# A change to a kernel

A Trainium2 kernel in raw Bass. Each change is traced through the code before it is run; then its result is given, and at the end why.

## The inputs

From the reference program:

~~~python
kernel_name = 'mk_seq_postln_d2_jaxref_r4_2f2ebc'
~~~

The reference program's inputs, by name, type and shape:

~~~text
L0_attn_x: float32 [8, 512, 256]
L0_attn_past_kv: float32 [16, 16, 16]
L0_attn_W_qkv: float32 [256, 768]
L0_attn_gn_weight: float32 [16]
L0_attn_gn_bias: float32 [16]
L0_ffn_W_fc: float32 [1024, 256]
L0_ffn_ln_w: float32 [1024]
L0_ffn_ln_b: float32 [1024]
L0_ffn_W_proj: float32 [256, 1024]
L1_attn_Wq: float32 [256, 256]
L1_attn_Wk: float32 [256, 256]
L1_attn_Wv: float32 [256, 256]
L1_attn_lambda_params: float32 [4]
L1_attn_g1: float32 [256]
L1_attn_g2: float32 [16]
L1_attn_g3: float32 [256]
L1_attn_W1: float32 [256, 256]
L1_attn_W2: float32 [256, 256]
L1_ffn_w_router: float32 [256, 8]
L1_ffn_wi: float32 [8, 256, 1024]
L1_ffn_wo: float32 [8, 1024, 256]
~~~

## The kernel

This version passes the check below. Parts that the changes do not touch are left out, as marked.

~~~python
from contextlib import ExitStack
import numpy as np
import concourse.bass as bass
from concourse import mybir
F32 = mybir.dt.float32
F32R = mybir.dt.float32r
BF16 = mybir.dt.bfloat16
I32 = mybir.dt.int32
U32 = mybir.dt.uint32
ALU = mybir.AluOpType
ACT = mybir.ActivationFunctionType
AX = mybir.AxisListType
P = 128
BATCH, SEQ, DIM = 8, 512, 256
# ... lines 15 to 17 left out
KD = DIM // P
HEADS, HD = 16, 16
HPK = P // HD
HID = 1024
NH = HID // P
# ... lines 23 to 29 left out
GROUPS = UNIT // P
HALF = 64
RING = 3
RUN = 4
ROWS4 = DIM // RUN
EXPERTS, CAP, TOPK, MGROUPS = 8, 160, 2, 2
TPG = TILES // MGROUPS
ROWS = MGROUPS * CAP
# ... lines 38 to 40 left out
SPARE = CAP - P
PAIRS = TOPK * TPG
def constant_table(names, of_them):
# ... lines 44 to 61 left out
    parts["first"] = np.tile(EXPERTS - np.arange(EXPERTS), (P, 1))
    parts["firsthalf"] = (p % HD < HD // 2).astype(np.float64)[:, None]
    parts["sums"] = np.stack([(p // 32 % 2 == k) / (32.0 * HID) for k in range(2)], 1)
    parts["rmseps"] = np.full((P, 1), RMS_EPS)
    parts["minushalf"] = np.full((P, HEADS), -0.5)
    parts["slots"] = np.tile(np.arange(CAP) + 1, (P, 1))
# ... lines 68 to 77 left out
LAYER0_CONSTS = ("block", "decay", "qdecay", "kdecay", "tiledecay", "even", "odd")
# ... lines 79 to 81 left out
class Signal:
    def __init__(self, net, ctx, name, head=0):
        self.sem = ctx.enter_context(net.nc.semaphore(name))
        self.head = head
        net.signals.append(self.sem)
        if head:
            net.nc.sync.sem_inc(self.sem, head)
    def after(self, count):
        return count + self.head
class Steps:
    def __init__(self, sem):
        self.sem, self.base, self.k = sem, 0, 0
# ... lines 94 to 102 left out
class Net:
    def __init__(self, nc, ctx, args):
        self.nc, self.args, self.ctx = nc, args, ctx
        self.sb = lambda name, shape, dt=F32: ctx.enter_context(nc.sbuf_tensor(name, shape, dt))
        self.passed = ctx.enter_context(nc.semaphore("passed"))
        self.passed_act = ctx.enter_context(nc.semaphore("passed_act"))
        self.passed_pool = ctx.enter_context(nc.semaphore("passed_pool"))
# ... lines 110 to 128 left out
        self.projections = ExitStack()
        self.room = self.att_res[:, :, :].rearrange("p a d -> p (a d)")
        self.wqkvT = self.room[:, 0:KD * 3 * DIM].rearrange("p (k n) -> p k n", k=KD)
        self.layer0 = ExitStack()
        early = lambda name, shape, dt=F32: self.layer0.enter_context(nc.sbuf_tensor(name, shape, dt))
# ... lines 134 to 136 left out
        self.wfcT = early("wfcT", [P, KD, HID], F32R)
# ... lines 138 to 140 left out
        self.signals = []
        self.par_in, self.g_in, self.wr_in = (Signal(self, ctx, n) for n in ("par_in", "g_in", "wr_in"))
        self.signals = []
        self.gnw, self.gnb = early("gnw", [P, KD]), early("gnb", [P, KD])
        self.w0_in, self.gn_in = Signal(self, ctx, "w0_in"), Signal(self, ctx, "gn_in")
        self.u0, self.u1 = early("u0", [P, DIM]), early("u1", [P, DIM])
def retention(net, ctx):
    nc, a = net.nc, net.args
    def sb(name, shape, dt=F32):
        return ctx.enter_context(nc.sbuf_tensor("r_" + name, shape, dt))
# ... lines 151 to 157 stand in the diff
    rT, yT, square = sb("rT", [P, KD, SEQ]), sb("yT", [P, KD, SEQ]), sb("square", [P, P])
    xin = [sb(f"xin{i}", [P, DIM]) for i in range(4)]
    two = range(2)
# ... lines 161 to 191 left out
    xT_ready = sig("xT_ready")
# ... lines 193 to 216 left out
    mv_ready = sig("mv_ready")
    rstd_ready = sig("rstd_ready")
# ... lines 219 to 225 stand in the diff
        with sp.Fori(0, BATCH) as b:
            for t in range(TPB):
# ... lines 228 to 232 left out
    def _(pool):
# ... lines 234 to 272 left out
    def _(act):
        def turn(b, t):
            act.wait_ge(x_turned.sem, x_turned.after(b * TPB + t + 1))
            nc.scalar.activation(xT[t % 2][:, :, :], pX.rearrange("p (k t) -> p k t", k=KD), ACT.Copy)\
                .then_inc(xT_ready.sem, 1)
        def take(b, t):
# ... lines 279 to 281 left out
            nc.scalar.activation(qT[t][:, :, :], pQ, ACT.Copy).then_inc(q_copied.sem, 1)
            nc.scalar.activation(qEO[t][:, :, 0, :], pQ, ACT.Copy, scale=net.table["even"])
            nc.scalar.activation(qEO[t][:, :, 1, :], pQ, ACT.Copy, scale=net.table["odd"])
            heads = pV.rearrange("p (g two e) -> p g two e", two=2, e=HD)
            for odd, half in enumerate((vE, vO)):
                nc.scalar.activation(half[t][:, :].rearrange("p (g two e) -> p g two e", two=2, e=HD)[:, :, odd, :],
                                     heads[:, :, odd, :], ACT.Copy)
            nc.scalar.activation(v[t][:, :], pV, ACT.Copy).then_inc(qv_taken.sem, 1)
        def result(b, t):
# ... lines 291 to 295 left out
            for k in range(KD):
                nc.scalar.activation(rT[:, k, t * P:(t + 1) * P], pR[:, k, :], ACT.Copy, accum_out=gst[:, 0, t, k:k + 1])
# ... lines 298 to 310 left out
        def batch(b, before):
# ... lines 312 to 314 left out
            for t in range(TPB):
# ... lines 316 to 319 left out
                if t == 1 and before:
# ... lines 321 to 323 left out
                elif before:
# ... lines 325 to 332 left out
    def _(pe):
        pe.wait_ge(w_in.sem, w_in.after(32))
        def turn(b, t):
            i = b * TPB + t
            pe.wait_ge(x_in[t].sem, x_in[t].after((b + 1) * 16))
            if t:
                pe.wait_ge(xT_ready.sem, xT_ready.after(i))
# ... lines 340 to 346 left out
        def project(b, t):
            i = b * TPB + t
            first = isinstance(b, int) and t == 0
            pe.wait_ge(xT_ready.sem, xT_ready.after(i + 1))
            if not first:
# ... lines 352 to 359 left out
            if not first:
# ... lines 361 to 367 left out
        def scores(b, t, before):
# ... lines 369 to 372 left out
            if before and t in (0, TPB - 1):
# ... lines 374 to 387 left out
        def carry_in(b, t, turned):
            i = b * TPB + t
            pe.wait_ge(xT_ready.sem, xT_ready.after(turned))
# ... lines 391 to 394 left out
            for half in range(KD):
                pe.matmul(pR[:, half, :], pkv[:, half, :], qT[t][:, half, :],
                          start=(half == 0), stop=False, skip_group_check=True)
            if t:
                pe.wait_ge(state_ready.sem, state_ready.after(b * (TPB - 1) + t))
                pe.wait_ge(qS_ready.sem, qS_ready.after(i + 1))
                for half in range(KD):
                    pe.matmul(pR[:, half, :], state[t % 2][:, half, :], qS[t][:, half, :],
                              start=False, stop=False, skip_group_check=True)
        def mix(b, t):
            i = b * TPB + t
            pe.wait_ge(s_taken.sem, s_taken.after(4 * i + 4))
            for g in range(4):
                half = g // 2
                for r in range(4):
                    rows = slice(32 * r, 32 * r + 32)
                    cols = slice(half * P + 32 * r, half * P + 32 * r + 32)
                    mm = pe.matmul(pR[rows, half, :], (vE, vO)[g % 2][t][:, cols], prob[t % 2][:, r, g, :],
                                   start=False, stop=(g == 3), skip_group_check=True)
# ... lines 414 to 436 left out
        def batch(b, before):
# ... lines 438 to 440 left out
            for t in range(TPB):
# ... lines 442 to 445 left out
                if t == 1 and before:
                    totals(b - 1)
                last = (b, t - 1) if t else (b - 1, TPB - 1) if before else None
                if last:
                    carry_in(*last, b * TPB + min(t + 3, TPB))
                scores(b, t, before)
# ... lines 452 to 456 left out
                if t >= 2 and before:
# ... lines 458 to 468 left out
    def _(dve):
        steps = Steps(dve_step.sem)
        dve.wait_ge(w_in.sem, w_in.after(32))
# ... lines 472 to 517 left out
        def group_var(b):
# ... lines 519 to 526 left out
            dve.tensor_tensor(var, ex2, var, ALU.subtract).then_inc(gvar_ready.sem, 1)
        def group_affine(b):
# ... lines 529 to 536 left out
            dve.tensor_tensor(shift, gnb[:, :], tmp, ALU.subtract).then_inc(affine.sem, 1)
# ... lines 538 to 549 left out
        def norm_rows(b, t):
            i = b * TPB + t
            dve.wait_ge(rstd_ready.sem, rstd_ready.after(i + 1))
            dve.tensor_scalar(flat(i), y1[t][:, :], mv[:, t, 0:1], rstd[:, t:t + 1], ALU.subtract, ALU.mult)
        def batch(b, before):
            take(b, 0)
            for t in range(TPB):
                if t + 1 < TPB:
                    take(b, t + 1)
                if t == 1 and before:
                    group_var(b - 1)
                decay(b, t)
                if t == 1 and before:
# ... lines 563 to 566 left out
                if t >= 2 and before:
# ... lines 568 to 571 left out
            if before:
# ... lines 573 to 585 left out
def rstd_of(pool, steps, out, var, eps, net, scale=1.0):
# ... lines 587 to 602 left out
class Phase:
    def __init__(self, net, ctx, prefix):
        self.net, self.ctx, self.prefix = net, ctx, prefix
    def sb(self, name, shape, dt=F32):
        return self.ctx.enter_context(self.net.nc.sbuf_tensor(f"{self.prefix}_{name}", shape, dt))
# ... lines 608 to 614 stand in the diff
    raw_fc = ph.sb("raw_fc", [P, NH, DIM])
    raw_pj = ph.sb("raw_pj", [P, KD, HID])
# ... lines 617 to 628 left out
    sums, total, quant, turned, taken, step = (ph.sig(n) for n in ("sums", "total", "quant", "turned", "taken", "step"))
    banks = []
    for n in range(5):
        dst = net.wqkvT[:, :, n * DIM:(n + 1) * DIM] if n < 3 else (net.w1T, net.w2T)[n - 3][:, :, :]
        banks.append(([(sq[n], m, k) for k in range(KD) for m in range(KD)], dst))
    SQUARES = len(banks)
    for k in range(KD):
        for c in range(0, NH, 4):
            banks.append(([(raw_fc, c + j, k) for j in range(4)], net.wfcT[:, k, c * P:(c + 4) * P]))
    for c in range(0, NH, 2):
        banks.append(([(raw_pj, m, c + j) for j in range(2) for m in range(KD)],
# ... lines 640 to 646 left out
    nc.all_engine_barrier()
    block = ctx.enter_context(nc.Block())
    @block.sync
    def _(sp):
# ... lines 651 to 653 left out
        for n, name in ((1, "Wk"), (2, "Wv")):
            rows = a["L1_attn_" + name].rearrange("(a i b) n -> i a b n" if n < 2 else "(b a i) n -> i a b n", i=RUN, a=HEADS // RUN)
            for i in range(RUN):
                first = i % 2 * ROWS4
                sp.dma_start(sq[n][first:first + ROWS4, i // 2, :], rows[i]).then_inc(sq_in.sem, 16)
# ... lines 659 to 679 left out
    def _(act):
        for n in range(SQUARES):
            dst = banks[n][1]
            act.wait_ge(turned.sem, turned.after(n + 1))
            nc.scalar.activation(dst, shaped(bank_of(n), dst), ACT.Copy).then_inc(taken_act.sem, 1)
    @block.vector
    def _(dve):
        steps = Steps(step.sem)
# ... lines 688 to 694 left out
        n = float(HID * DIM)
# ... lines 696 to 701 left out
        for j, raw in enumerate((raw_fc, raw_pj)):
            flat = raw[:, :, :].rearrange("p c n -> p (c n)")
# ... lines 704 to 708 left out
        for n in range(SQUARES, len(banks)):
            dst = banks[n][1]
            dve.wait_ge(turned.sem, turned.after(n + 1))
# ... lines 712 to 723 left out
    def _(pe):
# ... lines 725 to 727 left out
        for n, (blocks, _) in enumerate(banks):
# ... lines 729 to 738 left out
            for j, (src, row, col) in enumerate(blocks):
                mm = pe.transpose(bank_of(n)[:, j, :], src[:, row, col * P:(col + 1) * P], net.table["ident"])
            mm.then_inc(turned.sem, 1)
# ... lines 742 to 746 left out
def ternary_ffn(net, ctx):
    nc = net.nc
    ph = Phase(net, ctx, "f")
    two, four = range(2), range(4)
# ... lines 751 to 763 left out
    turned, xh_ready, xl_ready = (ph.sig(n) for n in ("turned", "xh_ready", "xl_ready"))
    up_made, gelued, high, split, squared = ph.sig("up_made"), ph.sig("gelued", 2), ph.sig("high"), ph.sig("split", NH), ph.sig("squared")
    down_made, y_taken = ph.sig("down_made", 4), ph.sig("y_taken", 2 * TPB)
    summed, sums_kept, sums_made, sums_taken = ph.sig("summed", 2), ph.sig("sums_kept"), ph.sig("sums_made"), ph.sig("sums_taken")
# ... lines 768 to 774 stand in the diff
        sp.wait_ge(zero_ready.sem, zero_ready.after(1))
        y_rows = net.y_dram.rearrange("(q a p) d -> q p a d", p=P, q=4)
# ... lines 777 to 781 left out
    def _(pe):
        def turn(b, k):
# ... lines 784 to 786 left out
            mm.then_inc(turned.sem, 1)
# ... lines 788 to 797 left out
        def down(b, c):
# ... lines 799 to 802 left out
            for t in range(TPB):
                out, cols = pY[b % 2][t // 2][:, t % 2, :], slice(t * P, (t + 1) * P)
                pe.matmul(out, gh[c % 4][:, cols], net.wpjT[:, c, :], start=(c == 0 and t % 2 == 0), stop=False, skip_group_check=True)
                mm = pe.matmul(out, gl[c % 4][:, cols], net.wpjT[:, c, :], start=False, stop=(c == NH - 1), skip_group_check=True)
# ... lines 807 to 840 left out
    def _(act):
        def take(b, k):
            act.wait_ge(turned.sem, turned.after(2 * b + k + 1))
            nc.scalar.activation(xh[b % 2][:, k, :], pX[:, :], ACT.Copy).then_inc(xh_ready.sem, 1)
# ... lines 845 to 850 left out
        def high_part(b, c):
# ... lines 852 to 854 left out
            nc.scalar.activation(gh[c % 4][:, :], g[c][:, :], ACT.Copy, scale=net.lnw[:, c:c + 1]).then_inc(high.sem, 1)
        def square(b, c):
            nc.scalar.activation(gg[c][:, :], g[c][:, :], ACT.Square).then_inc(squared.sem, 1)
        def keep_sums(b):
            act.wait_ge(summed.sem, summed.after(2 * b + 2))
            nc.scalar.activation(strips[:, :], pS[:, :], ACT.Copy).then_inc(sums_kept.sem, 1)
# ... lines 861 to 876 left out
    def _(pool):
# ... lines 878 to 895 left out
    def _(dve):
        steps = Steps(step.sem)
        dve.memset(zero_row[:, :], 0.0).then_inc(zero_ready.sem, 1)
        def low(b, k):
            dve.wait_ge(xh_ready.sem, xh_ready.after(2 * b + k + 1))
            dve.tensor_tensor(xl[b % 2][:, k, :], pX[:, :], xh[b % 2][:, k, :], ALU.subtract).then_inc(xl_ready.sem, 1)
        def low_part(b, c):
            n = NH * b + c
            dve.wait_ge(high.sem, high.after(n + 1))
            dve.wait_ge(down_made.sem, down_made.after(n + 1 - 4))
            dve.scalar_tensor_tensor(out=gl[c % 4][:, :], in0=g[c][:, :], scalar=net.lnw[:, c:c + 1], in1=gh[c % 4][:, :],
                                     op0=ALU.mult, op1=ALU.subtract).then_inc(split.sem, 1)
# ... lines 908 to 911 left out
        def moments(b):
# ... lines 913 to 919 left out
            dve.tensor_tensor(var[:, :], both[:, :, 1], var[:, :], ALU.subtract).then_inc(var_ready.sem, 1)
# ... lines 921 to 941 left out
        def norm(b):
            dve.wait_ge(yrs_ready.sem, yrs_ready.after(b + 1))
            for t in range(TPB):
                ins = dve.tensor_scalar(net.x_res[:, b * TPB + t, :], y[:, t, :], ymv[:, t, 0:1], yrs[:, t:t + 1], ALU.subtract, ALU.mult)
            ins.then_inc(steps.sem, 1)
            dve.wait_ge(steps.sem, steps.done(1))
        for k in range(KD):
            low(0, k)
        for b in range(BATCH + 1):
            for c in range(NH):
# ... lines 952 to 957 left out
                if b + 1 < BATCH and c in (3, 6):
                    low(b + 1, (c - 3) // 3)
# ... lines 960 to 968 left out
def attention_inputs(net, ctx):
    nc, a = net.nc, net.args
    ph = Phase(net, ctx, "q")
    two = range(2)
    held = lambda name, shape, dt=F32: net.projections.enter_context(nc.sbuf_tensor(name, shape, dt))
    net.ring = [held(f"t_ring{i}", [P, GROUPS * HEADS // RUN, HALF * RUN]) for i in range(RING)]
    net.q = [held(f"t_q{i}", [P, HEADS, HALF]) for i in two]
    own, net.signals = net.signals, []
    net.ring_zeroed = Signal(net, net.projections, "ring_zeroed")
    net.ring_in = [Signal(net, net.projections, f"ring_in{i}") for i in range(RING)]
    net.q_in = [Signal(net, net.projections, f"q_in{i}") for i in two]
    net.signals = own
# ... lines 981 to 991 left out
    pX = [ph.ps(f"pX{k}", [P, SEQ]) for k in range(KD)]
# ... lines 993 to 1006 stand in the diff
        for b in range(BATCH):
# ... lines 1008 to 1028 left out
    def _(act):
        def take(b, p):
            act.wait_ge(turned.sem, turned.after(b + 1))
            for k in range(KD):
                ins = nc.scalar.activation(xT[p][:, k, :], pX[k][:, :], ACT.Copy, scale=g1[:, k:k + 1])
            ins.then_inc(xT_ready.sem, 1)
        def body(b, p, before, behind):
# ... lines 1036 to 1040 left out
            if behind:
                take(b + 1, 1 - p)
        def clear(r, quarter):
            dst = net.ring[r][:, :, :].rearrange("p c n -> p (c n)")
            n = dst.shape[1] // 4
            nc.scalar.activation(dst[:, quarter * n:(quarter + 1) * n], nothing[:, :].broadcast_to([P, n]), ACT.Copy)\
# ... lines 1047 to 1060 left out
    def _(pe):
        def front(b, p):
            pe.wait_ge(xn_ready.sem, xn_ready.after(b + 1))
            if not (isinstance(b, int) and b == 0):
                pe.wait_ge(xT_ready.sem, xT_ready.after(b))
# ... lines 1066 to 1068 left out
            mm.then_inc(turned.sem, 1)
        def body(b, p, before, behind):
            pe.wait_ge(xT_ready.sem, xT_ready.after(b + 1))
            for n in range(ITEMS):
# ... lines 1073 to 1081 left out
                if n == 3 and behind:
# ... lines 1083 to 1086 left out
    def _(dve):
        steps = Steps(step.sem)
# ... lines 1089 to 1091 left out
        def norm(b, p):
            if not isinstance(b, int) or b >= 2:
                dve.wait_ge(turned.sem, turned.after(b - 1))
# ... lines 1095 to 1097 left out
            ins.then_inc(xn_ready.sem, 1)
        def body(b, p, before, behind):
            if behind:
                norm(b + 1, 1 - p)
            for n in range(ITEMS):
# ... lines 1103 to 1111 left out
                if n < 2:
                    ins = dve.tensor_scalar(res_q[:, n, :], rl[n % 2][:, :], 1.0, qscale[:, :], ALU.subtract, ALU.mult)
                for half in two if n >= 2 else ():
                    dst = res[n // KD][0:ROWS4, :, n % KD * 2 + half]
                    rows = slice(half * ROWS4, (half + 1) * ROWS4)
                    if n < 4:
                        ins = dve.tensor_scalar(dst, rl[n % 2][rows, :], 1.0, None, ALU.subtract)
# ... lines 1119 to 1124 left out
        dve.tensor_tensor(lmb[:, 0:1], lmb[:, 2:3], lmb[:, 3:4], ALU.subtract).then_inc(steps.sem, 1)
# ... lines 1126 to 1130 left out
        dve.tensor_tensor(lmb[:, 1:2], lmb[:, 1:2], lmb[:, 0:1], ALU.subtract).then_inc(steps.sem, 1)
# ... lines 1132 to 1135 left out
def load_queries(net, sp, m):
    for j in range(GROUPS):
        first = (m // 2 * GROUPS + j) * P + m % 2 * HALF
        src = net.q_dram.rearrange("(h e) t -> e h t", e=HD)[:, :, first:first + HALF]
        sp.dma_start(net.q[m % 2][j * HD:(j + 1) * HD, :, :], src).then_inc(net.q_in[m % 2].sem, 16)
def load_diagonal(net, sp, part, m, i):
    runs = HEADS // RUN
    for j in range(GROUPS):
        first = ((m // 2 * GROUPS + j) * P + m % 2 * HALF) * RUN
        src = net.kv_dram[part].rearrange("(a p) t -> p a t", p=HD)[:, :, first:first + HALF * RUN]
        sp.dma_start(net.ring[i % RING][j * HD:(j + 1) * HD, j * runs:(j + 1) * runs, :], src).then_inc(net.ring_in[i % RING].sem, 16)
# ... lines 1147 to 1150 left out
def per_token_attention(net, ctx):
    nc, a = net.nc, net.args
    ph = Phase(net, ctx, "t")
    two = range(2)
# ... lines 1155 to 1171 left out
        ph.sig(n, 4) for n in ("a_made", "a_taken", "t_made", "t_taken", "o_made", "o_taken", "u_made", "u_taken"))
    w_made, w_squared, w_scaled, summed = (ph.sig(n, 2) for n in ("w_made", "w_squared", "w_scaled", "summed"))
# ... lines 1174 to 1180 stand in the diff
        for m in range(1, CHUNKS):
            if m >= 2:
# ... lines 1183 to 1189 left out
    def _(pe):
# ... lines 1191 to 1253 left out
    def _(act):
        def take_scores(n):
            act.wait_ge(a_made.sem, a_made.after(n + 1))
            act.wait_ge(t_made.sem, t_made.after(n - 1))
            nc.scalar.activation(sc[n % 2][:, :, :], pA[n % 2][:, :, :], ACT.Copy).then_inc(a_taken.sem, 1)
        def take_mixes(n):
            act.wait_ge(o_made.sem, o_made.after(n + 1))
            act.wait_ge(u_made.sem, u_made.after(n - 1))
            nc.scalar.activation(mx[n % 2][:, :, :], pO[n % 2][:, :, :], ACT.Copy).then_inc(o_taken.sem, 1)
# ... lines 1263 to 1269 left out
        def square_rows(u, first):
            act.wait_ge(scaled.sem, scaled.after(u + 1))
            for j in range(first, first + 2):
# ... lines 1273 to 1276 left out
            if first + 2 == GROUPS:
# ... lines 1278 to 1294 left out
    def _(dve):
        steps = Steps(step.sem)
# ... lines 1297 to 1372 left out
def attention_mlp_and_route(net, ctx):
    nc, a = net.nc, net.args
    ph = Phase(net, ctx, "m")
    net.wi = [net.sb(f"wi{i}", [P, KD, HID]) for i in range(2)]
    net.wo = [net.sb(f"wo{i}", [P, NH, DIM]) for i in range(2)]
    own, net.signals = net.signals, []
# ... lines 1379 to 1384 stand in the diff
    ac = ph.sb("ac", [P, TPB, DIM])
    aT = ph.sb("aT", [P, KD, SEQ])
# ... lines 1387 to 1397 left out
    copied, turned, aT_ready = (ph.sig(n) for n in ("copied", "turned", "aT_ready"))
    h_made, gelued, y_made, y_taken = ph.sig("h_made"), ph.sig("gelued"), ph.sig("y_made", 2), ph.sig("y_taken", 2)
    s_ready, mv_ready, yrs_ready, xn_ready = (ph.sig(n) for n in ("s_ready", "mv_ready", "yrs_ready", "xn_ready"))
    z_turned, xT_ready, l_made, l_taken = ph.sig("z_turned", 2), ph.sig("xT_ready", 1), ph.sig("l_made", 1), ph.sig("l_taken", 1)
    step, pool_step = ph.sig("step"), ph.sig("pool_step")
    lg = net.lg
    pr, s8, tmp = ph.sb("pr", [P, TILES, EXPERTS]), ph.sb("s8", [P, TILES, EXPERTS]), ph.sb("tmp", [P, TILES, EXPERTS])
    m1 = ph.sb("m1", [P, TILES])
# ... lines 1406 to 1412 stand in the diff
    route, route_in = ph.sb("route", [P, CONSTS.shape[1] - KEPT]), ph.sig("route_in")
    slots, sources = (route[:, at - KEPT:at - KEPT + n] for at, n in (WHERE["slots"], WHERE["sources"]))
    pI = [pZ, pX[:, 0, :]]
    shifted, exped, mask_ready, p_made, p_taken = (ph.sig(n) for n in ("shifted", "exped", "mask_ready", "p_made", "p_taken"))
    given_ready, hot_ready, ids_made, x_id_ready = (ph.sig(n) for n in ("given_ready", "hot_ready", "ids_made", "x_id_ready"))
    x_kept, x_out, tables_ready = ph.sig("x_kept"), ph.sig("x_out"), ph.sig("tables_ready")
    GB = BATCH // MGROUPS
    def all_batches(eng, body, steps=None, per=0):
        body(0, False, True)
        with eng.Fori(1, GB) as b:
# ... lines 1423 to 1425 left out
            if steps:
# ... lines 1427 to 1434 stand in the diff
            load_expert(net, sp, e, e)
# ... lines 1436 to 1442 left out
    def _(pool):
# ... lines 1444 to 1449 left out
        def body(b, before, behind):
            pool.wait_ge(mv_ready.sem, mv_ready.after(b + 1))
            rstd_of(pool, steps, yrs[:, :], ymv[:, :, 1], LN_EPS, net).then_inc(yrs_ready.sem, 1)
            if behind:
# ... lines 1454 to 1465 left out
    def _(pe):
        pe.wait_ge(net.wr_in.sem, net.wr_in.after(16))
        pe.wait_ge(tables_ready.sem, tables_ready.after(2))
        def turn(b):
# ... lines 1470 to 1475 left out
            mm.then_inc(turned.sem, 1)
# ... lines 1477 to 1493 left out
        def turn_x(b, k):
            if k == 0:
                pe.wait_ge(xn_ready.sem, xn_ready.after(b + 1))
            pe.wait_ge(xT_ready.sem, xT_ready.after(2 * b + k))
# ... lines 1498 to 1500 left out
        def logits(b):
            pe.wait_ge(xT_ready.sem, xT_ready.after(2 * b + 2))
# ... lines 1503 to 1509 left out
        def count(g, kept):
# ... lines 1511 to 1513 left out
            pe.matmul(pC, tri[:, :], chosen.rearrange("p n e -> p (n e)"), start=True, stop=False, skip_group_check=True)
            for n in range(PAIRS - 1):
                behind = PAIRS - 1 - n
                mm = pe.matmul(pC[:, (n + 1) * EXPERTS:], ones[:, :], chosen[:, n:n + 1, :].broadcast_to([P, behind, EXPERTS]),
                               start=False, stop=(behind == 1), skip_group_check=True)
            mm.then_inc(p_made.sem, 1)
        def ids(g):
            if g == 0:
                pe.wait_ge(xT_ready.sem, xT_ready.after(2 * BATCH))
            pe.wait_ge(given_ready.sem, given_ready.after(g + 1))
            for n in range(PAIRS):
# ... lines 1525 to 1532 stand in the diff
                turn_x(b - 1, 0)
            if behind:
                turn(b + 1)
            down(b)
            if before:
                turn_x(b - 1, 1)
            if behind:
                up(b + 1)
            if before:
# ... lines 1542 to 1554 left out
    def _(act):
        def copy(b):
            act.sem_inc(net.passed_act, 1)
            for t in range(TPB):
                att = net.att_res[:, bass.ds(b * TPB + t, 1), :].rearrange("p a d -> p (a d)")
                ins = nc.scalar.activation(ac[:, t, :], att, ACT.Copy)
            ins.then_inc(copied.sem, 1)
        def take(b):
            act.wait_ge(turned.sem, turned.after(b + 1))
            nc.scalar.activation(aT[:, :, :], pX[:, :, :], ACT.Copy).then_inc(aT_ready.sem, 1)
# ... lines 1565 to 1570 left out
        def take_x(b, k):
            act.wait_ge(z_turned.sem, z_turned.after(2 * b + k + 1))
            act.wait_ge(l_made.sem, l_made.after(b))
            nc.scalar.activation(xT[:, k, :], pZ[:, :], ACT.Copy).then_inc(xT_ready.sem, 1)
# ... lines 1575 to 1578 left out
        def body(b, before, behind):
            if behind:
                copy(b + 1)
            if before:
                take_x(b - 1, 0)
            if behind:
                take(b + 1)
            if before:
                take_x(b - 1, 1)
            if behind:
# ... lines 1589 to 1593 left out
        gelu(0)
        all_batches(act, body)
# ... lines 1596 to 1601 stand in the diff
        def rows(b):
            dve.wait_ge(s_ready.sem, s_ready.after(b + 1))
# ... lines 1604 to 1616 left out
        def norm(b):
            dve.wait_ge(yrs_ready.sem, yrs_ready.after(b + 1))
            dve.wait_ge(z_turned.sem, z_turned.after(2 * b))
            for t in range(TPB):
                ins = dve.tensor_scalar(xn[:, t, :], y[:, t, :], ymv[:, t, 0:1], yrs[:, t:t + 1], ALU.subtract, ALU.mult)
            ins.then_inc(xn_ready.sem, 1)
            for t in range(TPB):
                ins = dve.tensor_scalar(tile_of(net, b * TPB + t), y[:, t, :], ymv[:, t, 0:1], yrs[:, t:t + 1], ALU.subtract, ALU.mult)
# ... lines 1625 to 1629 left out
        def choose(g):
# ... lines 1631 to 1637 left out
            dve.tensor_tensor(lgg, lgg, each(m1g), ALU.subtract).then_inc(shifted.sem, 1)
# ... lines 1639 to 1645 left out
            first = net.table["first"].rearrange("p (a e) -> p a e", a=1).broadcast_to([P, TPG, EXPERTS])
            for k in range(TOPK):
# ... lines 1648 to 1650 left out
                dve.tensor_tensor(s8g, prg, each(gate), ALU.is_equal).then_inc(steps.sem, 1)
                dve.wait_ge(steps.sem, steps.done(1))
                dve.tensor_tensor(s8g, s8g, first, ALU.mult).then_inc(steps.sem, 1)
# ... lines 1654 to 1656 left out
                dve.tensor_tensor(chosen, s8g, each(m1g), ALU.is_equal).then_inc(steps.sem, 1)
# ... lines 1658 to 1662 left out
        def give(g):
            chosen = mask[:, g, :, :, :].rearrange("p k t (a e) -> p (k t) a e", a=1).broadcast_to([P, PAIRS, 3, EXPERTS])
            what = sources[:, g * PAIRS * 3:(g + 1) * PAIRS * 3].rearrange("p (n v a) -> p n v a", v=3, a=1)
            dve.wait_ge(mask_ready.sem, mask_ready.after(g + 1))
            dve.tensor_tensor(given[:, g, :, :, :], chosen, what.broadcast_to([P, PAIRS, 3, EXPERTS]), ALU.mult).then_inc(given_ready.sem, 1)
        def place(g):
            dve.wait_ge(p_made.sem, p_made.after(g + 1))
            dve.tensor_tensor(pos[:, :, :].rearrange("p n e -> p (n e)"), pC, mask[:, g, :, :, :].rearrange("p k t e -> p (k t e)"), ALU.mult)\
                .then_inc(p_taken.sem, 1)
            dve.wait_ge(p_taken.sem, p_taken.after(g + 1))
# ... lines 1673 to 1682 stand in the diff
            mine = slice(g * SPARE, (g + 1) * SPARE)
            each = [(pI[g][:, 24 * i:24 * i + 24].rearrange("p (v e) -> p e v", v=3), i) for i in two]
# ... lines 1685 to 1698 left out
        def body(b, before, behind):
            rows(b)
            norm(b)
            if before:
# ... lines 1703 to 1715 left out
        give(1)
        keep_ids(0)
# ... lines 1718 to 1723 stand in the diff
    sp.dma_start(net.wo[p][:, :, :], a["L1_ffn_wo"][bass.ds(e, 1), :, :].rearrange("a (k p) n -> p (a k) n", p=P)).then_inc(net.w_in[p].sem, 16)
def fetch_rows(net, pool, e, r):
# ... lines 1726 to 1729 left out
def experts(net, ctx):
    nc = net.nc
# ... lines 1732 to 1739 stand in the diff
    yo = [ph.sb(f"yo{i}", [P, 3, DIM]) for i in two]
    pX = [ph.ps(f"pX{k}", [P, ROWS]) for k in range(KD)]
    pH = [ph.ps(f"pH{i}", [P, ROWS]) for i in range(4)]
    pD = [ph.ps(f"pD{i}", [P, DIM]) for i in two]
# ... lines 1744 to 1750 stand in the diff
    def in_pairs(eng, body, steps=None, per=0):
        with eng.Fori(0, EXPERTS // 2 - 1) as i:
# ... lines 1753 to 1755 left out
                body(2 * i + p, p, True)
            if steps:
# ... lines 1758 to 1764 stand in the diff
        for e in range(2, EXPERTS):
            sp.wait_ge(d_made.sem, d_made.after(3 * (e - 1)))
            load_expert(net, sp, e, e % 2)
    @block.gpsimd
    def _(pool):
# ... lines 1770 to 1778 left out
        for e in range(EXPERTS):
            if e + 2 < EXPERTS:
                pool.wait_ge(turned.sem, turned.after(e + 1))
# ... lines 1782 to 1791 left out
    def _(pe):
        def front(e, p):
# ... lines 1794 to 1796 left out
            for k in range(KD):
                for r, (r0, n) in enumerate(RTILES):
                    mm = pe.transpose(pX[k][:, r0:r0 + n], xr[p][0:n, r, k * P:(k + 1) * P], net.table["ident"][0:n, 0:n])
            mm.then_inc(turned.sem, 1)
        def body(e, p, behind):
            pe.wait_ge(wi_split.sem, wi_split.after(e + 1))
            pe.wait_ge(x_split.sem, x_split.after(e + 1))
            for c in range(NH):
                if later(e, 1) or c >= 4:
                    pe.wait_ge(h_split.sem, h_split.after(NH * e + c - 3))
                terms = [(w, x, k) for w, x in ((wih, xh), (wih, xl), (wil, xh)) for k in range(KD)]
                for j, (w, x, k) in enumerate(terms):
                    mm = pe.matmul(pH[c % 4][:, :], w[:, k, c * P:(c + 1) * P], x[p][:, k, :], start=(j == 0), stop=(j == len(terms) - 1))
                mm.then_inc(h_made.sem, 1)
            if behind:
                front(e + 1, 1 - p)
            pe.wait_ge(wo_split.sem, wo_split.after(e + 1))
            pe.wait_ge(h_split.sem, h_split.after(NH * (e + 1)))
            for r, (c0, n) in enumerate(DTILES):
                if r == 2:
                    pe.wait_ge(d_act.sem, d_act.after(2 * e + 1))
                elif later(e, 1):
# ... lines 1819 to 1822 left out
                terms = [(h, w, c) for h, w in ((hh, woh), (hh, wol), (hl, woh)) for c in range(NH)]
                for j, (h, w, c) in enumerate(terms):
                    mm = pe.matmul(pD[r % 2][0:n, :], h[:, c, c0:c0 + n], w[:, c, :], start=(j == 0), stop=(j == len(terms) - 1))
                mm.then_inc(d_made.sem, 1)
        front(0, 0)
        in_pairs(pe, body)
    @block.scalar
    def _(act):
        def wi_part(e, p):
            act.wait_ge(w_in[p].sem, w_in[p].after(16 * (e - p) + 32))
            if later(e, 1):
                act.wait_ge(h_made.sem, h_made.after(NH * e))
            nc.scalar.activation(wih[:, :, :], wi[p][:, :, :], ACT.Copy).then_inc(wi_high.sem, 1)
        def wo_part(e, p):
            if later(e, 1):
                act.wait_ge(d_made.sem, d_made.after(3 * e))
            nc.scalar.activation(woh[:, :, :], wo[p][:, :, :], ACT.Copy).then_inc(wo_high.sem, 1)
        def body(e, p, behind):
# ... lines 1841 to 1845 left out
            if behind:
                wi_part(e + 1, 1 - p)
            act.wait_ge(yo_free.sem, yo_free.after(e + 1 - 2))
            for r in (0, 2):
                n = DTILES[r][1]
                act.wait_ge(d_made.sem, d_made.after(3 * e + r + 1))
# ... lines 1852 to 1859 stand in the diff
        def wi_part(e, p):
            dve.wait_ge(wi_high.sem, wi_high.after(e + 1))
            dve.tensor_tensor(wil[:, :, :], wi[p][:, :, :], wih[:, :, :], ALU.subtract).then_inc(wi_split.sem, 1)
        def wo_part(e, p):
            dve.wait_ge(wo_high.sem, wo_high.after(e + 1))
            dve.tensor_tensor(wol[:, :, :], wo[p][:, :, :], woh[:, :, :], ALU.subtract).then_inc(wo_split.sem, 1)
        def front(e, p):
            dve.wait_ge(turned.sem, turned.after(e + 1))
            for k in range(KD):
                ins = dve.tensor_copy(xh[p][:, k, :], pX[k][:, :])
            ins.then_inc(step.sem, 1)
            dve.wait_ge(step.sem, step.after(e + 1))
            for k in range(KD):
                ins = dve.tensor_tensor(xl[p][:, k, :], pX[k][:, :], xh[p][:, k, :], ALU.subtract)
            ins.then_inc(x_split.sem, 1)
        def body(e, p, behind):
            for c in range(NH):
                dve.wait_ge(h_high.sem, h_high.after(NH * e + c + 1))
                dve.scalar_tensor_tensor(out=hl[:, c, :], in0=pH[c % 4][:, :], scalar=0.0, in1=hh[:, c, :],
                                         op0=ALU.max, op1=ALU.subtract).then_inc(h_split.sem, 1)
                if c == 3 and later(e, 1):
                    wo_part(e, p)
            if behind:
                front(e + 1, 1 - p)
                wi_part(e + 1, 1 - p)
# ... lines 1885 to 1892 stand in the diff
    nc = net.nc
    ph = Phase(net, ctx, "c")
# ... lines 1895 to 1899 left out
    stored = [ph.sig(f"stored{i}") for i in range(2)]
    ya_used, ymv_ready, yrs_ready, normed, step, pool_step = (
# ... lines 1902 to 1908 stand in the diff
        steps = Steps(pool_step.sem)
        for b in range(BATCH):
# ... lines 1911 to 1913 left out
    def _(dve):
        steps = Steps(step.sem)
# ... lines 1916 to 1935 left out
        def norm_rows(b):
# ... lines 1937 to 1939 left out
            for t in range(TPB):
                ins = dve.tensor_scalar(yo[b % 2][:, t, :], y[b % 2][:, t, :], ymv[b % 2][:, t, 0:1], yrs[b % 2][:, t, :], ALU.subtract, ALU.mult)
# ... lines 1942 to 1948 left out
    def _(sp):
# ... lines 1950 to 1960 left out
        for st in stored:
# ... lines 1962 to 1981 stand in the diff
            with ExitStack() as ctx:
                done = ctx.enter_context(nc.semaphore("shown"))
                block = ctx.enter_context(nc.Block())
                src = net.att_res if shown == "att" else net.x_res
                @block.sync
                def _(sp):
# ... lines 1988 to 2003 left out
~~~

## The check

Each version is built for the chip and then run in the instruction-level simulator with its race detector on. The run must end, and the outputs must be finite and agree with the reference within bounds. A version can fail by a data race, a semaphore race, a deadlock, NaN or inf, wrong values, a read of memory that it has not written, or a refusal by the build. The simulator fills memory that was never written with NaN and refuses most reads of bytes that still belong to an earlier tile.

## Change 1, to the kernel above

~~~diff
--- before.py
+++ after.py
@@ -151,7 +151,7 @@
     def ps(name, shape):
         return ctx.enter_context(nc.psum_tensor("r_" + name, shape, F32))
     def sig(name, head=0):
-        return Signal(net, ctx, "r_" + name, head)
+        return Signal(net, net.short, "r_" + name, head)
     w, pkv_raw, w_in = net.w, net.pkv_raw, net.w0_in
     pkv = sb("pkv", [P, KD, P])
     gnw, gnb, gn_in = net.gnw, net.gnb, net.gn_in
@@ -219,7 +219,6 @@
     pool_step = sig("pool_step")
     dve_step = sig("dve_step")
     x_rows = a["L0_attn_x"].rearrange("b (t p) d -> (b t) p d", p=P)
-    nc.all_engine_barrier()
     block = ctx.enter_context(nc.Block())
     @block.sync
     def _(sp):
@@ -608,7 +607,7 @@
     def ps(self, name, shape):
         return self.ctx.enter_context(self.net.nc.psum_tensor(f"{self.prefix}_{name}", shape, F32))
     def sig(self, name, head=0):
-        return Signal(self.net, self.ctx, f"{self.prefix}_{name}", head)
+        return Signal(self.net, self.net.short, f"{self.prefix}_{name}", head)
 def prepare(net, ctx):
     nc, a = net.nc, net.args
     ph = Phase(net, ctx, "w")
@@ -768,7 +767,6 @@
     var_ready, rs_ready, rows_ready, yrs_ready = (ph.sig(n) for n in ("var_ready", "rs_ready", "rows_ready", "yrs_ready"))
     q_rs_ready = ph.sig("q_rs_ready", 1)
     step, pool_step = ph.sig("step"), ph.sig("pool_step")
-    nc.all_engine_barrier()
     block = ctx.enter_context(nc.Block())
     @block.sync
     def _(sp):
@@ -993,14 +991,13 @@
     pE = [ph.ps(f"pE{i}", [P, SEQ]) for i in range(4)]
     pV = [ph.ps(f"pV{i}", [P, SEQ]) for i in two]
     lam_ready, exp_lam = (ph.sig(n) for n in ("lam_ready", "exp_lam"))
-    xn_ready, turned, xT_ready = (ph.sig(n, 1) for n in ("xn_ready", "turned", "xT_ready"))
+    xn_ready, turned, xT_ready = (ph.sig(n) for n in ("xn_ready", "turned", "xT_ready"))
     e_made, e_taken, v_made = ph.sig("e_made"), ph.sig("e_taken", 4), ph.sig("v_made")
     item_ready = ph.sig("item_ready", 6)
     stored = [ph.sig(f"stored{n}", 16) for n in range(3)]
     step, nothing_ready = ph.sig("step"), ph.sig("nothing_ready")
     nothing = ph.sb("nothing", [P, 1])
     ITEMS = 3 * KD
-    nc.all_engine_barrier()
     block = ctx.enter_context(nc.Block())
     @block.sync
     def _(sp):
@@ -1174,7 +1171,6 @@
     root_ready, scaled, es_ready, er_ready, done = (ph.sig(n) for n in ("root_ready", "scaled", "es_ready", "er_ready", "done"))
     row_squared, step = ph.sig("row_squared"), ph.sig("step")
     att = net.att_res
-    nc.all_engine_barrier()
     block = ctx.enter_context(nc.Block())
     @block.sync
     def _(sp):
@@ -1379,6 +1375,10 @@
     net.w_in = [Signal(net, net.ctx, f"w_in{i}") for i in range(2)]
     net.xr = [net.sb(f"xr{i}", [P, 3, DIM]) for i in range(2)]
     net.x_in = [Signal(net, net.ctx, f"x_in{i}") for i in range(2)]
+    net.wih, net.wil = (net.sb(n, [P, KD, HID], F32R) for n in ("wih", "wil"))
+    net.woh, net.wol = (net.sb(n, [P, NH, DIM], F32R) for n in ("woh", "wol"))
+    net.wi_high, net.wi_split, net.wo_high, net.wo_split = (
+        Signal(net, net.ctx, n) for n in ("wi_high", "wi_split", "wo_high", "wo_split"))
     net.signals = own
     two = range(2)
     wr = net.wr
@@ -1406,7 +1406,7 @@
     big = [P, MGROUPS, TOPK, TPG, EXPERTS]
     mask, pos = ph.sb("mask", big, BF16), ph.sb("pos", [P, PAIRS, EXPERTS])
     posk = ph.sb("posk", [P, MGROUPS, PAIRS])
-    hot = [ph.sb(f"hot{g}", [P, PAIRS, CAP], BF16) for g in two]
+    hot = ph.sb("hot", [P, PAIRS, CAP], BF16)
     given = ph.sb("given", [P, MGROUPS, PAIRS, 3, EXPERTS], BF16)
     tri, ones = ph.sb("tri", [P, P], BF16), ph.sb("ones", [P, P], BF16)
     idf = ph.sb("idf", [P, 2, 2, EXPERTS])
@@ -1427,8 +1427,7 @@
                 steps.leave(GB - 1)
         for b in range(GB, BATCH):
             body(b, True, b < BATCH - 1)
-    nc.all_engine_barrier()
-    block = ctx.enter_context(nc.Block())
+    block = ctx.enter_context(nc.Block(no_gpsimd_drain=True))
     @block.sync
     def _(sp):
         for e in range(2):
@@ -1525,8 +1524,8 @@
                 if n % 8 == 0:
                     pe.wait_ge(hot_ready.sem, hot_ready.after(4 * g + n // 8 + 1))
                 what = given[:, g, n, :, :].rearrange("p v e -> p (v e)")
-                pe.matmul(pI[g][:, 0:24], hot[g][:, n, 0:P], what, start=(n == 0), stop=(n == PAIRS - 1), skip_group_check=True)
-                mm = pe.matmul(pI[g][:, 24:48], hot[g][:, n, SPARE:CAP], what, start=False, stop=(n == PAIRS - 1), skip_group_check=True)
+                pe.matmul(pI[g][:, 0:24], hot[:, n, 0:P], what, start=(n == 0), stop=(n == PAIRS - 1), skip_group_check=True)
+                mm = pe.matmul(pI[g][:, 24:48], hot[:, n, SPARE:CAP], what, start=False, stop=(n == PAIRS - 1), skip_group_check=True)
             mm.then_inc(ids_made.sem, 1)
         def body(b, before, behind):
             if before:
@@ -1596,6 +1595,9 @@
         take_x(BATCH - 1, 0)
         take_x(BATCH - 1, 1)
         exp(1)
+        act.wait_ge(net.w_in[0].sem, net.w_in[0].after(32))
+        nc.scalar.activation(net.wih[:, :, :], net.wi[0][:, :, :], ACT.Copy).then_inc(net.wi_high.sem, 1)
+        nc.scalar.activation(net.woh[:, :, :], net.wo[0][:, :, :], ACT.Copy).then_inc(net.wo_high.sem, 1)
     @block.vector
     def _(dve):
         steps = Steps(step.sem)
@@ -1673,10 +1675,12 @@
             dve.tensor_reduce(posk[:, g, :], pos[:, :, :], AX.X, ALU.add).then_inc(steps.sem, 1)
             dve.wait_ge(steps.sem, steps.done(1))
         def one_hot(g):
+            if g:
+                dve.wait_ge(ids_made.sem, ids_made.after(g))
             numbers = slots.rearrange("p (a c) -> p a c", a=1).broadcast_to([P, 8, CAP])
             for q in range(4):
                 places = posk[:, g, 8 * q:8 * q + 8].rearrange("p (n a) -> p n a", a=1).broadcast_to([P, 8, CAP])
-                dve.tensor_tensor(hot[g][:, 8 * q:8 * q + 8, :], numbers, places, ALU.is_equal).then_inc(hot_ready.sem, 1)
+                dve.tensor_tensor(hot[:, 8 * q:8 * q + 8, :], numbers, places, ALU.is_equal).then_inc(hot_ready.sem, 1)
         def keep_ids(g):
             dve.wait_ge(ids_made.sem, ids_made.after(g + 1))
             last = slice(P - SPARE, P)
@@ -1718,6 +1722,10 @@
         place(1)
         one_hot(1)
         keep_ids(1)
+        dve.wait_ge(net.wi_high.sem, net.wi_high.after(1))
+        dve.tensor_tensor(net.wil[:, :, :], net.wi[0][:, :, :], net.wih[:, :, :], ALU.subtract).then_inc(net.wi_split.sem, 1)
+        dve.wait_ge(net.wo_high.sem, net.wo_high.after(1))
+        dve.tensor_tensor(net.wol[:, :, :], net.wo[0][:, :, :], net.woh[:, :, :], ALU.subtract).then_inc(net.wo_split.sem, 1)
 def load_expert(net, sp, e, p):
     a = net.args
     sp.dma_start(net.wi[p][:, :, :], a["L1_ffn_wi"][bass.ds(e, 1), :, :].rearrange("a (k p) n -> p (a k) n", p=P)).then_inc(net.w_in[p].sem, 16)
@@ -1732,8 +1740,7 @@
     ph = Phase(net, ctx, "e")
     two = range(2)
     wi, wo, w_in = net.wi, net.wo, net.w_in
-    wih, wil = (ph.sb(n, [P, KD, HID], F32R) for n in ("wih", "wil"))
-    woh, wol = (ph.sb(n, [P, NH, DIM], F32R) for n in ("woh", "wol"))
+    wih, wil, woh, wol = net.wih, net.wil, net.woh, net.wol
     xr, x_in = net.xr, net.x_in
     xh, xl = ([ph.sb(f"{n}{i}", [P, KD, ROWS], F32R) for i in two] for n in ("xh", "xl"))
     hh, hl = (ph.sb(n, [P, NH, ROWS], F32R) for n in ("hh", "hl"))
@@ -1744,7 +1751,8 @@
     stored, yo_free = [ph.sig(f"stored{i}") for i in two], ph.sig("yo_free", 2)
     turned, x_split, h_made, h_high, h_split, d_made, d_act, d_dve = (
         ph.sig(n, 3) for n in ("turned", "x_split", "h_made", "h_high", "h_split", "d_made", "d_act", "d_dve"))
-    wi_high, wi_split, wo_high, wo_split, step = (ph.sig(n) for n in ("wi_high", "wi_split", "wo_high", "wo_split", "step"))
+    wi_high, wi_split, wo_high, wo_split = net.wi_high, net.wi_split, net.wo_high, net.wo_split
+    step = ph.sig("step")
     DTILES = RTILES
     def later(i, n):
         return not isinstance(i, int) or i >= n
@@ -1758,7 +1766,6 @@
                 steps.leave(EXPERTS // 2 - 1)
         body(EXPERTS - 2, 0, True)
         body(EXPERTS - 1, 1, False)
-    nc.all_engine_barrier()
     block = ctx.enter_context(nc.Block())
     @block.sync
     def _(sp):
@@ -1852,8 +1859,6 @@
                 nc.scalar.activation(yo[p][0:n, r, :], pD[0][0:n, :], ACT.Copy).then_inc(d_act.sem, 1)
             if behind:
                 wo_part(e + 1, 1 - p)
-        wi_part(0, 0)
-        wo_part(0, 0)
         in_pairs(act, body)
     @block.vector
     def _(dve):
@@ -1885,8 +1890,6 @@
             dve.wait_ge(yo_free.sem, yo_free.after(e + 1 - 2))
             dve.wait_ge(d_made.sem, d_made.after(3 * e + 2))
             dve.tensor_copy(yo[p][:, 1, :], pD[1][:, :]).then_inc(d_dve.sem, 1)
-        wi_part(0, 0)
-        wo_part(0, 0)
         front(0, 0)
         in_pairs(dve, body)
 def combine(net, ctx):
@@ -1902,7 +1905,6 @@
         ph.sig(n) for n in ("ya_used", "ymv_ready", "yrs_ready", "normed", "step", "pool_step"))
     out_rows = net.out.rearrange("b (t p) d -> b p t d", p=P)
     y_rows = net.y_dram.rearrange("(k b t p) d -> k b p t d", k=TOPK, b=BATCH, p=P)
-    nc.all_engine_barrier()
     block = ctx.enter_context(nc.Block())
     @block.gpsimd
     def _(pool):
@@ -1962,20 +1964,32 @@
             sp.wait_ge(st.sem, st.after(16 * BATCH // 2))
 PHASES = [prepare, retention, ternary_ffn, attention_inputs, per_token_attention, attention_mlp_and_route, experts, combine]
 FINAL = True
+def neighbours(numbers):
+    runs = []
+    for n in sorted(numbers):
+        if runs and runs[-1][1] == n:
+            runs[-1][1] = n + 1
+        else:
+            runs.append([n, n + 1])
+    return runs
 def program(nc, args, out, phases=len(PHASES), shown=False):
     with ExitStack() as whole:
         net = Net(nc, whole, args)
         net.out = out
+        before = ExitStack()
         for phase in PHASES[:phases]:
-            net.signals = []
+            net.signals, net.short = [], ExitStack()
             with ExitStack() as ctx:
                 phase(net, ctx)
             if phase is ternary_ffn:
                 net.layer0.close()
             if phase is per_token_attention:
                 net.projections.close()
-            for sem in net.signals:
-                nc.sync.sem_clear(sem)
+            before.close()
+            before = net.short
+            for first, behind in neighbours(sem.num for sem in net.signals):
+                nc.sync.sem_clear(range(first, behind))
+        before.close()
         net.layer0.close()
         net.projections.close()
         if shown:
~~~

### Trace

1. Hunks in order.
- `sig` in `retention` and `Phase.sig`: semaphores are entered on `net.short`, not on `ctx`.
- Seven `nc.all_engine_barrier()` calls go (retention, ternary, attention inputs, per token, route, experts, combine). The text of `prepare` is not altered.
- Attention inputs: `xn_ready`, `turned`, `xT_ready` lose their head of 1.
- Route: `wih/wil/woh/wol` and four signals move to `net`; `hot` becomes one buffer; the block takes `no_gpsimd_drain=True`; PE and DVE index the single `hot`; ACT and DVE gain the split of expert 0.
- Experts: aliases replace allocations, and the two pairs of `wi_part(0, 0)`, `wo_part(0, 0)` go.
- `program`: range clears, and a phase's semaphores are freed one phase later.

2. Single `hot`. Its writer is `one_hot(g)` and its reader is PE `ids(g)`. Could `one_hot(1)` overwrite rows still streaming for g=0? It now begins with `dve.wait_ge(ids_made.sem, ids_made.after(g))`, value 1. `ids_made` is raised by the last matmul of `ids(0)`, n=31. The Trainium skill's tensor engine page says MATMULs start and complete in program order, so that increment covers all 64 reads. PE `ids(1)` waits `hot_ready.after(4 * g + n // 8 + 1)` = 5, 6, 7, 8, and the four writes of g=1 give exactly those values. Could the new wait deadlock? `ids(0)` needs `given_ready` 1 and `hot_ready` 1..4, and `keep_ids(0)`, printed before `place(1)`, already waits for `ids_made` 1. The wait adds no new edge.

3. Expert 0 split, ACT side. `act.wait_ge(net.w_in[0].sem, net.w_in[0].after(32))`: `load_expert(net, sp, 0, 0)` in the same block raises `w_in[0]` by 16 for wi and 16 for wo, so 32 means both have landed. ACT then writes `wih` and `woh`, raising `wi_high` and `wo_high` to 1. The operands are fp32 in SBUF in and F32R in SBUF out, the forms that the removed calls used. `wil` and `wol` on DVE wait for those values of 1, subtract, and raise the split signals to 1. Every byte is written before it is read.

4. Counts on entering experts. The four signals are created while `net.signals` is the throwaway list and before `net.signals = own`, so the phase end does not clear them. PE `body(0)` waits `wi_split.after(1)` and `wo_split.after(1)`, already 1. ACT `wi_part(1, 1)` waits `w_in[1]` for 32 and `h_made.after(8)`, so `wih` is not overwritten before chunk 7 of expert 0 is done; DVE then takes `wi_high.after(2)`. DVE `wo_part(1)` runs at c=3 of body 1 and waits `wo_high` 2; ACT raised it after `d_made.after(3)`. For e=7 the last counts are 8. `wi[0]` is refilled for e=2 only after `d_made.after(3)`, and the `wil` read belongs to an earlier block. The counts agree.

5. Space. The four tensors add 2·1024·4 = 8192 bytes each, 32768 in all, to route and combine; `hot` gives back 32·160·2 = 10240 in route. The full total cannot be formed from the printed lines. They are entered before route's own tensors, next to `xr`, so lifetimes nest.

6. Heads removed in attention inputs. Does any wait become negative? `norm(b)` waits `turned.after(b - 1)` only for a register b or b >= 2; a register b of 1 gives 0, which passes. `front(b)` waits `xT_ready.after(b)` and skips an integer 0. `take(0)` waits 1. No printed wait needs the head. The removal also matters positively: DVE can raise `xn_ready` twice (`norm(0)`, `norm(1)`) with no wait on `turned`, so a wait of 2 could have been met by two DVE increments instead of head plus one.

7. Remaining heads without a barrier. `net.nc.sync.sem_inc(self.sem, head)` is now unordered with the block's other engines. Can a wait be satisfied too early? A wait is k + head, and sync contributes at most head, so at least k producer increments are always in. A late head only delays. As data ordering this is sound.

8. Can different increments meet such a wait? Ternary: DVE `low_part(0)` waits `down_made.after(-3)` = 1, and that head is issued after the head of `split`, so the `split` increments follow their head. Route: `turn_x(0, 0)` waits `xT_ready.after(0)` = 1, a head issued after that of `z_turned`; `take_x(0, 0)` waits `l_made.after(0)` = 1, issued after that of `xT_ready`. These chains put producers behind their heads.

9. Experts is looser. PE raises `h_made` for c = 0..3 of expert 0 with no `h_split` wait. `x_split.after(1)` = 4 puts it behind the heads of `turned` and `x_split`, but `h_made`'s head is the next instruction on sync. On paper, ACT's wait for 4 could be met by head 3 plus one, or by four PE increments. Those four come after transposes, DVE splits and 24 matmuls of 320 columns, while sync has only a short run of increments left. By step 7 either way implies chunk 0 is done. A strict detector could still name it; this stays open.

10. Clears. Sync clears phase N's semaphores after N's block. With `before.close()` those numbers come free only after block N+1. Sync passes through that block in between, so a reuse in N+2 follows the clear if a block's end joins the engines; the Block code is not printed. `ring_in` and the other `net.projections` signals are freed right after per-token. They too are created while `net.signals` is a throwaway list, so the phase end does not clear them. `sem_clear(range(...))` receives consecutive runs from `neighbours`, gaps left out between separate runs, so no live foreign semaphore is hit.

11. `no_gpsimd_drain=True`: Pool's row fetches may be outstanding at the end of the block. They write `net.xr` and raise `net.x_in`, both at net lifetime and uncleared; consumers wait on `x_in`. The offsets must also serve later experts, though their allocation is not printed.

12. Weighing. No certain fault was found. The riskiest new access is PE's read of `wih/wil` written in another block, closed by `pe.wait_ge(wi_split.sem, wi_split.after(e + 1))`. What remains possible is a semaphore race over a head such as `h_made`'s, ahead of any space refusal. The forecast is a pass, with a semaphore race as the main alternative.

Verdict before the run: it passes the check (chance of passing: 64 in 100).

### Result

The version passed the check. It also gave the right result on a Trainium2 chip.

## Why change 1 passed

A near version failed with a semaphore race:

~~~text
SemaphoreRace: PE (I-10506) waits for semaphore $157 e_wo_split >= 1, which can be met by SP (I-8879) (incremented it to 1) and also by DVE (I-9947) (incremented it to 2): on hardware the wait may pass after either.
~~~

From that version to this one (the hunks that bear on the fault; 4 others are left out):

~~~diff
--- before.py
+++ after.py
@@ -1378,5 +1378,6 @@
     net.wih, net.wil = (net.sb(n, [P, KD, HID], F32R) for n in ("wih", "wil"))
     net.woh, net.wol = (net.sb(n, [P, NH, DIM], F32R) for n in ("woh", "wol"))
-    net.w_split = Signal(net, net.ctx, "w_split")
+    net.wi_high, net.wi_split, net.wo_high, net.wo_split = (
+        Signal(net, net.ctx, n) for n in ("wi_high", "wi_split", "wo_high", "wo_split"))
     net.signals = own
     two = range(2)
@@ -1723,7 +1723,8 @@
         one_hot(1)
         keep_ids(1)
-        for n, (low, raw, high) in enumerate(((net.wil, net.wi[0], net.wih), (net.wol, net.wo[0], net.woh))):
-            dve.wait_ge(w_high.sem, w_high.after(n + 1))
-            dve.tensor_tensor(low[:, :, :], raw[:, :, :], high[:, :, :], ALU.subtract).then_inc(net.w_split.sem, 1)
+        dve.wait_ge(net.wi_high.sem, net.wi_high.after(1))
+        dve.tensor_tensor(net.wil[:, :, :], net.wi[0][:, :, :], net.wih[:, :, :], ALU.subtract).then_inc(net.wi_split.sem, 1)
+        dve.wait_ge(net.wo_high.sem, net.wo_high.after(1))
+        dve.tensor_tensor(net.wol[:, :, :], net.wo[0][:, :, :], net.woh[:, :, :], ALU.subtract).then_inc(net.wo_split.sem, 1)
 def load_expert(net, sp, e, p):
     a = net.args
@@ -1751,5 +1752,5 @@
     turned, x_split, h_made, h_high, h_split, d_made, d_act, d_dve = (
         ph.sig(n, 3) for n in ("turned", "x_split", "h_made", "h_high", "h_split", "d_made", "d_act", "d_dve"))
-    wi_high, wi_split, wo_high, wo_split = (ph.sig(n, 1) for n in ("wi_high", "wi_split", "wo_high", "wo_split"))
+    wi_high, wi_split, wo_high, wo_split = net.wi_high, net.wi_split, net.wo_high, net.wo_split
     step = ph.sig("step")
     DTILES = RTILES
@@ -1817,5 +1818,5 @@
             if behind:
                 front(e + 1, 1 - p)
-            pe.wait_ge(wo_split.sem, wo_split.after(e))
+            pe.wait_ge(wo_split.sem, wo_split.after(e + 1))
             pe.wait_ge(h_split.sem, h_split.after(NH * (e + 1)))
             for r, (c0, n) in enumerate(DTILES):
@@ -1864,8 +1864,8 @@
     def _(dve):
         def wi_part(e, p):
-            dve.wait_ge(wi_high.sem, wi_high.after(e))
+            dve.wait_ge(wi_high.sem, wi_high.after(e + 1))
             dve.tensor_tensor(wil[:, :, :], wi[p][:, :, :], wih[:, :, :], ALU.subtract).then_inc(wi_split.sem, 1)
         def wo_part(e, p):
-            dve.wait_ge(wo_high.sem, wo_high.after(e))
+            dve.wait_ge(wo_high.sem, wo_high.after(e + 1))
             dve.tensor_tensor(wol[:, :, :], wo[p][:, :, :], woh[:, :, :], ALU.subtract).then_inc(wo_split.sem, 1)
         def front(e, p):
~~~

The easiest place to break was PE's first wait on `wo_split` in experts. `in_pairs` calls `body(2 * i + p, p, True)` under `Fori(0, EXPERTS // 2 - 1)`, and `later` is true for any non-int. So DVE likely runs `wo_part` at c == 3 even on trip e = 0 (part of `in_pairs` is left out).

In the near version `wo_split` and `wo_high` had a head of 1 from SP. That repeat waited `wo_high.after(0)` = 1, met by the head, and raised `wo_split` to 2. PE's first wait, `wo_split.after(0)` = 1, was unordered with it: the SP and DVE increments the message names. `wo_part` for e = 1 is not a candidate: it waits for ACT behind expert 0's `d_made`, hence behind PE's wait.

Now the signals have no head, and `.then_inc(net.wo_split.sem, 1)` in route makes DVE the only incrementer. PE's `wo_split.after(e + 1)` can be met by DVE alone. The likely repeat leaves the count one ahead, yet PE also waits `h_split.after(NH * (e + 1))`; DVE's increments for c = 4..7 come after `wo_part` on its queue, so `wol` is complete before PE reads it. The rule, that an increment which could meet a wait in place of one that it counted must be ordered after the wait or after the increments that it counted, fits the message.

The trace in hindsight. The forecast was right. Step 4 decided it by finding the four signals headless and uncleared, but never asked who else could meet the `wo_split` wait, and missed the likely repeat of `wo_part` on the first trip. With that repeat `wo_split` ends at 9 (one in route, one repeat, seven for e = 1..7), so "For e=7 the last counts are 8" is likely false for that signal. Step 9 is likely false: "PE raises `h_made` for c = 0..3 of expert 0 with no `h_split` wait". With a loop register, `later(e, 1)` holds, so PE waits for c, that is 0, 1, 2, 3; the wait for 1 needs SP's `h_split` head, issued after `h_made`'s, or DVE's increment for chunk 0, which stands behind ACT's wait for 4 and so, after a single PE increment, needs `h_made`'s head too; four increments cannot precede that head. The pass settles that doubt for the checker. Steps 10 and 11 rested on left-out code for the block's end and the row fetches.

To carry over. When a semaphore with a head replaces a first producer's count, check whether a first-trip wait equal to the head can also be met by a loop body's increment, counting guards that a loop register always makes true.
